# A change to a kernel

A Trainium2 kernel in raw Bass. Each change is traced through the code before it is run; then its result is given, and at the end why.

## The inputs

The reference program's inputs, by name, type and shape:

~~~text
x: float32 [128, 32, 512]
itok_B_78_3631: int32 [128]
itok_B_0_15: int32 [128]
itok_B_2_6: int32 [128]
L0_cond_log_dt: float32 [32]
L0_cond_C: float32 [32, 64, 2]
L0_cond_log_A_real: float32 [32, 64]
L0_cond_A_imag: float32 [32, 64]
L0_cond_D: float32 [32]
L1_cond_weights: float32 [16, 32, 32]
L2_cond_weights: float32 [16, 32, 32]
L3_cond_W_gate: float32 [1376, 512]
L3_cond_W_up: float32 [1376, 512]
L3_cond_W_down: float32 [512, 1376]
L3_cond_A_gate: float32 [1, 16, 16, 512]
L3_cond_B_gate: float32 [1, 16, 1376, 16]
L3_cond_A_up: float32 [1, 16, 16, 512]
L3_cond_B_up: float32 [1, 16, 1376, 16]
L3_cond_A_down: float32 [1, 16, 16, 1376]
L3_cond_B_down: float32 [1, 16, 512, 16]
~~~

## The kernel

This version passes the check below. Parts that the changes do not touch are left out, as marked.

~~~python
import math
from contextlib import ExitStack
import concourse.bass as bass
from concourse import mybir
ALU = mybir.AluOpType
ACT = mybir.ActivationFunctionType
F32 = mybir.dt.float32
F32R = mybir.dt.float32r
I32 = mybir.dt.int32
SP, ACTE = mybir.EngineType.SP, mybir.EngineType.Activation
B, C, T = 128, 32, 512
NS = 64
NCOND = 16
F = 1376
NA, RANK = 16, 16
P = 128
KT = T // P
FT = -(-F // P)
FTAIL = F - (FT - 1) * P
FP = FT * P
UI, UN = 32, T // 32
GB = P // C
NG = 2
BB = NG * GB
TB = BB * C
NBLK = B // BB
WGU = 2 * KT * FP
TN = GB * C
NT = B // GB
PAIRS = ((8, 11), (0, 4), (4, 8))
FW = {q: min(b * P, F) - a * P for q, (a, b) in enumerate(PAIRS)}
NAG = 2 * GB * RANK
KW = 2 * F + NAG
OFF_U = F + NAG
NAD = GB * RANK
DW = NAD + T + NAD
DH = (NAD + T) // 2
WA, WAD, WB, WBD = RANK * 2 * KT, RANK * FT, FT * 2 * P, T
WDJ = ((0, 4), (4, 8), (8, 11))
NW = 2 * KT + len(WDJ)
ROUND = 12582912.0
PIC = 3.1415925
# ... lines 43 to 46 left out
K_ID, K_BLK = 0, 128
K_N = 384
K_T, K_PU, K_PV, K_S = 0, 512, 528, 560
K_PN = 568
NTP = 4
NUW = 6
NWE, NUE, NUF = 6, 10, 14
NW_KF, NW_T, NW_MLP = 4, 40, 30
UCOLS, VCOLS = C * UN, C * UI
X_SB = UCOLS
X_SBH = UCOLS + C
X_V = UCOLS + 2 * C
X_COS = X_V + VCOLS
X_CB = X_COS + UCOLS
X_N = X_CB + C
def cond_resid_kernel(nc, xT, x, lens, idx, ssm, dskip, cst, cstp, w1t, w2, wall, ta, tad, tb, tbd, out):
    kpad = nc.dram_tensor("kpad", (C, P + T), F32, kind="Internal").ap()
    x1p = nc.dram_tensor("x1p", (B * C, T), F32, kind="Internal").ap()
    tm_d = nc.dram_tensor("tm_d", (NCOND, C, 2, C), F32, kind="Internal").ap()
    x1p_bct = x1p.rearrange("(b c) t -> b c t", c=C)
    ctx = ExitStack()
    with ctx:
        def sem(name):
            return ctx.enter_context(nc.semaphore(name))
        def sbin(stack):
            return lambda name, shape, dt=F32: stack.enter_context(nc.sbuf_tensor(name, shape, dt))
        ps = ctx.enter_context(nc.psum_tensor("ps", [P, 8, 512], F32))
        gub = [ps[:, n, :] for n in range(4)]
        atp = ps[:, 4, :]
        misc = ps[:, 5, :]
        acc = [ps[:, 6 + n, 0:DH] for n in range(2)]
# ... lines 78 to 80 left out
        def split_buffers(name, shape):
            hi = sbin(ctx)(name + "_hi", shape, F32R)
            with ExitStack() as raw_only:
                raw = sbin(raw_only)(name + "_raw", shape)
            return hi, raw, sbin(ctx)(name + "_lo", shape, F32R)
# ... lines 86 to 93 left out
        wbd = sb("wbd", [P, 2, 2, P], F32R)
# ... lines 95 to 116 left out
        adraw = sb("adraw", [P, GB * WAD])
        x1_hi, xa, x1_lo = split_buffers("x1", [P, T])
        x1s = [x1_hi, x1_lo]
        xb = sb("xb", [P, T])
        prep = ExitStack()
        sb = sbin(prep)
# ... lines 123 to 130 left out
        zer = sb("zer", [C, P])
        kf = sb("kf", [UN, C, UI])
        prep.close()
        conv = ExitStack()
        sb = sbin(conv)
        tr = sb("tr", [P, NTP, 2, T])
        yo = sb("yo", [P, 2, 2, T])
        ux = sb("ux", [P, C // 2 - 2 * NUW, 2, KT * B])
        conv.close()
        sb = sbin(ctx)
        brs.append(sb("braw1", [P, 4 * 2 * P]))
        bst = sb("bst", [P, 2, 4 * 2 * P], F32R)
        bdst = sb("bdst", [P, T], F32R)
        x3n = sb("x3n", [P, 2, T])
        x3s = [sb("x3_hi", [P, KT, TN], F32R), sb("x3_lo", [P, KT, TN], F32R)]
        x3m = sb("x3m", [P, T])
        act_t = sb("act_t", [P, T])
        ats = [sb("at_hi", [P, T], F32R), sb("at_lo", [P, T], F32R)]
        tm = sb("tm", [P, 2, P])
        ts2 = [sb("t_hi", [P, 2, P], F32R), sb("t_lo", [P, 2, P], F32R)]
        tr2 = sb("tr2", [P, 2, P])
        tdm = sb("tdm", [P, P])
        tdr = sb("tdr", [P, P])
        tds = [sb("td_hi", [P, P], F32R), sb("td_lo", [P, P], F32R)]
        outb = sb("outb", [P, T])
        names = """pk cst cstp small lens w12 zer kf kout wm wms tst tt0 tt1 tt2 tt3 x0
            a1 da dch ph tg kuv kps whi wlo wlv y
            ev yst0 yst1 wz msk
            xin xsum x1hi x1lo wbd x3mm x3n x3t x3hi x3lo
            ag aghi aglo ad adhi adlo b0 b1 bhi blo bd bdhi bdlo
            bfree la tm tmt thi2 tlo2 x3k gu silu mul att atv dn ahi alo td tdm tdt tdhi tdlo accd evac ost""".split() + [
            f"wl{n}" for n in range(NW)] + [f"u{q}" for q in range(C // 2)]
        s = {n: sem("s_" + n) for n in names}
        def at(eng, value):
            return value if isinstance(value, int) else eng.snap(value)
        ident = cs[:, K_ID:K_ID + P]
        tvals = csp[:, K_T:K_T + T]
        def u_pair(q):
            return (ub[:, q] if q < NUW else ua[:, q - NUW] if q < 2 * NUW else ux[:, q - 2 * NUW])
        def load_toeplitz(eng, q):
            src = kpad[2 * q:2 * q + 2, 0:T]
            src = bass.AP(src.tensor, src.offset, [[1, P], [P + T, 2], [1, T]])
            eng.dma_start(tr[:, q % NTP], src).then_inc(s[f"tt{q % NTP}"], 16)
        def load_u(eng, q):
            eng.dma_start(u_pair(q), xT[2 * q:2 * q + 2].rearrange("c p w -> p c w")).then_inc(s[f"u{q}"], 16)
        def entries(engine, i, which, count, lo, hi):
            row = ixs[0:1, bass.ds((i * 2 + which) * BB + lo, hi - lo)]
            _, values = nc.values_load_multi_w_load_instructions(row, engines=(engine,), min_val=0, max_val=count - 1)
            return [bass.ds(v, 1) for v in values]
        pu = csp[:, K_PU:K_PU + UN]
        pv = csp[:, K_PV:K_PV + UI]
        def outer(eng, dst, col, powers, n):
            return eng.tensor_tensor(dst.rearrange("p (h n) -> p h n", n=n),
                                     sm[:, col, :].unsqueeze(2).to_broadcast([P, C, n]),
                                     powers.unsqueeze(1).to_broadcast([P, C, n]), ALU.mult)
        def at_end(n):
            return x3s[n][:].rearrange("p k n -> p (k n)")
        def w_part(gate_up, down, n):
            if n < 2 * KT:
                u, k = n // KT, n % KT
                return gate_up[:, k, u * OFF_U:u * OFF_U + F]
            j0, j1 = WDJ[n - 2 * KT]
            return down[:, j0:j1, NAD:NAD + T]
        def w_hbm(n):
            if n < 2 * KT:
                return wall[:, n * FP:n * FP + F]
            j0, j1 = WDJ[n - 2 * KT]
            return wall[:, WGU + j0 * T:WGU + j1 * T].rearrange("p (j t) -> p j t", t=T)
        def ad_slot(tile, p):
            o = (NAD + T) * p
            return tile[:, :, o:o + NAD]
        def ag_view(tile, u):
            o = F + u * NAD
            return tile[:, :, o:o + NAD].rearrange("p k (b r) -> p k b r", r=RANK)
        def ag_from(u):
            return agraw[:].rearrange("p (b r u k) -> p u k b r", b=GB, u=2, k=KT)[:, u]
        def ad_view(tile, p):
            return ad_slot(tile, p).rearrange("p j (b r) -> p j b r", r=RANK)
        def ad_from():
            return adraw[:].rearrange("p (b r j) -> p j b r", b=GB, j=FT)
        def b_view(p, q):
            n = PAIRS[q][1] - PAIRS[q][0]
            return bst[:, (p + q) % 2, 0:n * 2 * P].rearrange("p (u j f) -> p j u f", u=2, f=P)
        def b_from(p, q):
            n = PAIRS[q][1] - PAIRS[q][0]
            return brs[(p + q) % 2][:, 0:n * 2 * P].rearrange("p (j u f) -> p j u f", u=2, f=P)
        block = ctx.enter_context(nc.Block())
        @block.sync
        def _(sp):
# ... lines 220 to 227 left out
            def load_w(n):
                sp.dma_start(w_part(wg_raw, wd_raw, n), w_hbm(n)).then_inc(s[f"wl{n}"], 16)
# ... lines 230 to 236 left out
            def load_wbd(t, e, p):
                if t is not None:
                    sp.wait_ge(s["x3mm"], t)
                for b in range(GB):
                    p0, p1 = b * C, (b + 1) * C
                    sp.dma_start(wbd[p0:p1, p, :, p0:p1].bitcast(F32), tm_d[e[b]].rearrange("a c l d -> (a c) l d")
                                 ).then_inc(s["wbd"], 16)
            def load_x(t):
                row = at(sp, t * TN)
                sp.wait_ge(s["x3mm"], t)
                sp.dma_start(xa[:], x1p[bass.ds(row, TN), :]).then_inc(s["xin"], 16)
                sp.dma_start(xb[:], x[bass.ds(row, TN), :]).then_inc(s["xin"], 16)
            def load_ag(t, e, first=False):
                if not first:
                    sp.wait_ge(s["aglo"], t)
                for b in range(GB):
                    sp.dma_start(agraw[:, b * WA:(b + 1) * WA], ta[e[b]].rearrange("a p w -> (a p) w")
                                 ).then_inc(s["ag"], 16)
            def load_ad(t, e, first=False):
                if not first:
                    sp.wait_ge(s["adlo"], t)
                for b in range(GB):
                    sp.dma_start(adraw[:, b * WAD:(b + 1) * WAD], tad[e[b]].rearrange("a p w -> (a p) w")
                                 ).then_inc(s["ad"], 16)
            def load_b(t, e, p, q, free=None):
                if free is not None:
                    sp.wait_ge(s["blo"], free)
                    sp.sem_inc(s["bfree"], 1)
                o, w = PAIRS[q][0] * 2 * P, (PAIRS[q][1] - PAIRS[q][0]) * 2 * P
                for b in range(GB):
                    rows = tb[e[b], :, o:o + w].rearrange("a k w -> (a k) w")
                    sp.dma_start(brs[(p + q) % 2][b * 2 * RANK:(b + 1) * 2 * RANK, 0:w],
                                 rows.unsqueeze(1).to_broadcast([RANK, 2, w])).then_inc(s[f"b{(p + q) % 2}"], 16)
            def load_bd(t, e, first=False):
                if not first:
                    sp.wait_ge(s["bdlo"], t)
                for b in range(GB):
                    rows = tbd[e[b]].rearrange("a k w -> (a k) w")
                    sp.dma_start(bdraw[b * 2 * RANK:(b + 1) * 2 * RANK, :],
                                 rows.unsqueeze(1).to_broadcast([RANK, 2, T])).then_inc(s["bd"], 16)
            def store_out(t):
                row = at(sp, t * TN)
                sp.wait_ge(s["evac"], t + 1)
                sp.dma_start(out[bass.ds(row, TN), :], outb[:]).then_inc(s["ost"], 16)
            def mix_data(t, e, p):
                load_x(t)
                load_wbd(t - 1, e, p)
            def tile_io(t, p, here, there, mixes, first=False, last=False):
                if not last:
                    load_ag(t + 1, there)
# ... lines 287 to 294 left out
                if not last:
                    load_b(t + 1, there, 1 - p, 1, t * 3 + 3)
                    load_bd(t + 1, there)
            def block_entries(i, last=False):
                return (entries(SP, i, 0, NA, 0, BB), None if last else entries(SP, i + 1, 0, NA, 0, GB),
                        None if last else entries(SP, i + 1, 1, NCOND, 0, BB))
            def block_io(i, of, first=False, last=False):
                here, there, mixes = of
                tile_io(i * 2, 0, here[0:GB], here[GB:], None if last else mixes[0:GB], first=first)
                tile_io(i * 2 + 1, 1, here[GB:], there, None if last else mixes[GB:], last=last)
# ... lines 305 to 317 left out
            def alongside(q):
# ... lines 319 to 323 left out
                if q == NUW + 1:
                    load_wbd(None, mixes[0:GB], 0)
                    sp.dma_start(xb[:], x[0:TN, :]).then_inc(s["x0"], 16)
                if q == NUW + 2:
                    load_ag(0, here[0:GB], True)
# ... lines 329 to 332 left out
                if q == NUW + 5:
                    load_bd(0, here[0:GB], True)
                    sp.wait_ge(s["wbd"], 16 * GB)
                    load_wbd(None, mixes[GB:], 1)
            def to_tile(c):
                sp.dma_start(xa[c:P:C, :], yo[0:GB, c // 2 % 2, c % 2, :]).then_inc(s["x0"], 16)
            def store_y(q):
                sp.dma_start(x1p_bct[:, 2 * q:2 * q + 2, :], yo[:, q % 2]).then_inc(s[f"yst{q % 2}"], 16)
            for q in range(C // 2 - 2):
                sp.wait_ge(s["ev"], 2 * q + 2)
                store_y(q)
                if q + NTP < C // 2:
                    load_toeplitz(sp, q + NTP)
                alongside(q)
            sp.wait_ge(s["ev"], C - 2)
            store_y(C // 2 - 2)
            to_tile(C - 4)
# ... lines 350 to 352 left out
            for b in range(GB):
                sp.dma_start(xa[b * C:b * C + C - 4, :], x1p[b * C:b * C + C - 4, :]).then_inc(s["x0"], 16)
            sp.wait_ge(s["ev"], C - 1)
            to_tile(C - 2)
            sp.wait_ge(s["ev"], C)
            to_tile(C - 1)
            store_y(C // 2 - 1)
# ... lines 360 to 368 left out
            for n, cols in enumerate((slice(0, DH), slice(DH, T))):
                sp.wait_ge(s["evac"], NT + n)
                sp.dma_start(out[(NT - 1) * TN:NT * TN, cols], outb[:, cols]).then_inc(s["ost"], 16)
            sp.wait_ge(s["ost"], 16 * (NT + 1))
        @block.gpsimd
        def _(pool):
            nc.gpsimd.memset(zer[:], 0.0).then_inc(s["zer"], 1)
            nc.gpsimd.memset(wbd[:].bitcast(F32), 0.0).then_inc(s["wz"], 1)
            def w_low(n):
                pool.wait_ge(s["whi"], n + 1)
                nc.gpsimd.tensor_tensor(w_part(wg_lo, wd_lo, n), w_part(wg_raw, wd_raw, n),
                                        w_part(wg_hi, wd_hi, n).bitcast(F32), ALU.subtract).then_inc(s["wlo"], 1)
            pool.wait_ge(s["kf"], 1)
            for n in (0, 1, 2, 3, 4, 5, 8, 9, 10):
                w_low(n)
            sub = nc.gpsimd.tensor_tensor
            def x_sum(t):
                pool.wait_ge(s["xin"], t * 32)
                sub(xa[:], xa[:], xb[:], ALU.add).then_inc(s["xsum"], 1)
            def x1_low(t):
                pool.wait_ge(s["x1hi"], t + 1)
                sub(x1_lo[:], xa[:], x1_hi[:].bitcast(F32), ALU.subtract).then_inc(s["x1lo"], 1)
            def ag_low(t):
                pool.wait_ge(s["aghi"], t + 1)
                for u in range(2):
                    last = sub(ag_view(wg_lo, u), ag_from(u), ag_view(wg_hi, u).bitcast(F32), ALU.subtract)
                last.then_inc(s["aglo"], 1)
            def ad_low(t, p):
                pool.wait_ge(s["adhi"], t + 1)
                sub(ad_view(wd_lo, p), ad_from(), ad_view(wd_hi, p).bitcast(F32), ALU.subtract).then_inc(s["adlo"], 1)
            def b_low(t, p, q):
                pool.wait_ge(s["bhi"], t * 3 + q + 1)
                v = b_view(p, q)
                sub(v, b_from(p, q), v.bitcast(F32), ALU.subtract).then_inc(s["blo"], 1)
            def bd_low(t):
                pool.wait_ge(s["bdhi"], t + 1)
                sub(bdst[:], bdraw[:], bdst[:].bitcast(F32), ALU.subtract).then_inc(s["bdlo"], 1)
            ag_low(0)
            ad_low(0, 0)
            b_low(0, 0, 0)
            def tile_lows(t, p, last=False):
                if not last:
                    x_sum(t + 1)
                    x1_low(t + 1)
                b_low(t, p, 1)
                if not last:
                    ag_low(t + 1)
                b_low(t, p, 2)
                bd_low(t)
                if not last:
                    ad_low(t + 1, 1 - p)
                    b_low(t + 1, 1 - p, 0)
# ... lines 421 to 426 left out
        def _(act):
            def w_high(chunks):
                for n in chunks:
                    act.wait_ge(s[f"wl{n}"], 16)
                    nc.scalar.activation(w_part(wg_hi, wd_hi, n), w_part(wg_raw, wd_raw, n), ACT.Copy
                                         ).then_inc(s["whi"], 1)
# ... lines 433 to 447 left out
            wm3 = wmp.rearrange("c (s d) -> c s d", d=C)
            nc.scalar.activation(wms[:, :, 0, :].bitcast(F32R), wm3, ACT.Copy).then_inc(s["wms"], 1)
            w_high(range(1, NWE))
            act.wait_ge(s["kf"], 1)
# ... lines 452 to 455 left out
            copy = nc.scalar.activation
            def x1_high(t):
                act.wait_ge(s["xsum"], t + 1)
                copy(x1_hi[:], xa[:], ACT.Copy).then_inc(s["x1hi"], 1)
            def x3_copy(t):
                act.wait_ge(s["x3mm"], t + 1)
                copy(x3m[:], misc, ACT.Copy).then_inc(s["x3n"], 1)
            def x3_keep(t, p, free=None):
                act.wait_ge(s["x3n"], t + 1)
                if free is not None:
                    act.wait_ge(s["evac"], free)
                copy(x3n[:, p, :], x3m[:], ACT.Copy).then_inc(s["x3k"], 1)
            def x3_high(t, free=None):
                act.wait_ge(s["x3t"], t + 1)
                if free is not None:
                    act.wait_ge(s["gu"], free)
                copy(x3s[0][:].rearrange("p k n -> p (k n)"), misc, ACT.Copy).then_inc(s["x3hi"], 1)
            def ag_high(t, first=False):
                act.wait_ge(s["ag"], (t + 1) * 16 * GB)
                if not first:
                    act.wait_ge(s["la"], t)
                for u in range(2):
                    last = copy(ag_view(wg_hi, u), ag_from(u), ACT.Copy)
                last.then_inc(s["aghi"], 1)
            def ad_high(t, p, free=None):
                act.wait_ge(s["ad"], (t + 1) * 16 * GB)
                if free is not None:
                    act.wait_ge(s["td"], free)
                copy(ad_view(wd_hi, p), ad_from(), ACT.Copy).then_inc(s["adhi"], 1)
            def b_high(t, p, q, free=None):
                slot = (p + q) % 2
                act.wait_ge(s[f"b{slot}"], (t * 3 + q - slot) * 8 * GB + 16 * GB)
                if free is not None:
                    act.wait_ge(s["gu"], free)
                copy(b_view(p, q), b_from(p, q), ACT.Copy, scale=odd[:, 0:1]).then_inc(s["bhi"], 1)
            def bd_high(t, first=False):
                act.wait_ge(s["bd"], (t + 1) * 16 * GB)
                if not first:
                    act.wait_ge(s["accd"], t)
                copy(bdst[:], bdraw[:], ACT.Copy, scale=odd[:, 0:1]).then_inc(s["bdhi"], 1)
            def silu(t, p, q):
                w = FW[q]
                act.wait_ge(s["gu"], t * 3 + q + 1)
                copy(act_t[:, 0:w], gub[2 * ((p + q) % 2)][:, 0:w], ACT.Silu).then_inc(s["silu"], 1)
            def a_high(t, q, to=None):
                n = PAIRS[q][1] - PAIRS[q][0]
                if q == 0:
                    act.wait_ge(s["att"], t + 1)
                elif to is not None:
                    act.wait_ge(s["att"], NT + 1)
                else:
                    act.wait_ge(s["dn"], t * 2 + q)
                    act.wait_ge(s["atv"], t * 2 + q)
                copy((ats[0] if to is None else to)[:, 0:n * P], atp[:, 0:n * P], ACT.Copy).then_inc(s["ahi"], 1)
            def t_high(t):
                act.wait_ge(s["tmt"], t + 1)
                copy(ts2[0][:], tr2[:], ACT.Copy).then_inc(s["thi2"], 1)
            def td_high(t):
                act.wait_ge(s["tdt"], t + 1)
                copy(tds[0][:], tdr[:], ACT.Copy).then_inc(s["tdhi"], 1)
            ag_high(0, True)
            ad_high(0, 0)
            act.wait_ge(s["msk"], 1)
            nc.scalar.activation(silu1[:], odd[:], ACT.Silu)
            x1_high(0)
            act.wait_ge(s["y"], C)
            act.wait_ge(s["yst0"], 16 * C // 4)
            act.wait_ge(s["yst1"], 16 * C // 4)
            b_high(0, 0, 0)
            x3_copy(0)
            x3_high(0)
            x3_keep(0, 0)
            def tile_act(t, p, first=False, last=False):
                if not first:
                    silu(t - 1, 1 - p, 2)
                if not last:
                    x1_high(t + 1)
                if not first:
                    a_high(t - 1, 2)
                t_high(t)
                if not last:
                    x3_copy(t + 1)
                b_high(t, p, 1, None if first else t * 3)
                silu(t, p, 0)
                if not last:
                    ag_high(t + 1)
                a_high(t, 0)
                if not first:
                    td_high(t - 1)
                b_high(t, p, 2, t * 3 + 1)
                silu(t, p, 1)
                bd_high(t, first)
                if not last:
                    x3_keep(t + 1, 1 - p, None if first else t)
                    ad_high(t + 1, 1 - p, None if first else t)
                    b_high(t + 1, 1 - p, 0, t * 3 + 2)
                a_high(t, 1)
                if not last:
                    x3_high(t + 1, t * 3 + 3)
            tile_act(0, 0, first=True)
            tile_act(1, 1)
            with act.Fori(1, NBLK - 1) as i:
                tile_act(i * 2, 0)
                tile_act(i * 2 + 1, 1)
            tile_act(NT - 2, 0)
            tile_act(NT - 1, 1, last=True)
            silu(NT - 1, 1, 2)
            a_high(NT - 1, 2, at_end(0))
            td_high(NT - 1)
        @block.vector
        def _(dve):
            chain = [0]
            def link(ins):
                chain[0] += 1
                ins.then_inc(s["dch"], 1)
                dve.wait_ge(s["dch"], chain[0])
            V = nc.vector
            def w_low(n):
                dve.wait_ge(s["whi"], n + 1)
                V.tensor_tensor(w_part(wg_lo, wd_lo, n), w_part(wg_raw, wd_raw, n),
                                w_part(wg_hi, wd_hi, n).bitcast(F32), ALU.subtract).then_inc(s["wlv"], 1)
            def v(n):
                return sm[:, n, :]
            DT, EA, A_, BI, TH = 0, 1, 2, 3, 4
            aim, cr, ci = pk[:, 2, :], pk[:, 3, :], pk[:, 4, :]
            dve.wait_ge(s["pk"], 16)
            ek, er, eq, e0 = sm[:, 5:7, :], sm[:, 7:9, :], sm[:, 9:11, :], sm[:, 11:13, :]
            link(V.tensor_scalar(e0, pk[:, 0:2, :], 87.0, -87.0, ALU.min, ALU.max))
            link(V.tensor_scalar(ek, e0, 1.0 / math.log(2.0), ROUND, ALU.mult, ALU.add))
            link(V.tensor_scalar(ek, ek, -ROUND, None, ALU.add))
            link(V.scalar_tensor_tensor(out=er, in0=ek, scalar=-L1, in1=e0, op0=ALU.mult, op1=ALU.add))
# ... lines 587 to 625 left out
            def pair(n):
                return sm[:, n:n + 2, :]
            def twice(a):
                return a.unsqueeze(1).to_broadcast([P, 2, C])
# ... lines 630 to 670 left out
            V.tensor_tensor(wms[:, :, 1, :].bitcast(F32R), wmp.rearrange("c (s d) -> c s d", d=C),
                            wms[:, :, 0, :], ALU.subtract).then_inc(s["wms"], 1)
            for n in range(2):
                dve.wait_ge(s["kps"], n + 1)
# ... lines 675 to 678 left out
            d0 = kf[0:1, :, 0:1].rearrange("i h j -> i (h j)")
            V.tensor_tensor(d0, d0, dsk[:], ALU.add).then_inc(s["kf"], 1)
            link(V.tensor_scalar(atp[:, 2 * P:3 * P], ident, 0.0, None, ALU.mult))
            link(V.tensor_reduce(odd[:], ident.rearrange("p (n e) -> p n e", e=2)[:, :, 1:2], mybir.AxisListType.XY, ALU.add))
# ... lines 683 to 686 left out
            for h in range(C):
# ... lines 688 to 691 left out
                if q >= 2:
                    dve.wait_ge(s[f"yst{q % 2}"], 16 * (q // 2))
                V.tensor_tensor(yo[:, q % 2, h % 2, :], yp[h % 4], mk[:], ALU.mult).then_inc(s["ev"], 1)
            tt = V.tensor_tensor
            def x3_low(t):
                dve.wait_ge(s["x3hi"], t + 1)
                tt(x3s[1][:].rearrange("p k n -> p (k n)"), misc, x3s[0][:].rearrange("p k n -> p (k n)").bitcast(F32),
                   ALU.subtract).then_inc(s["x3lo"], 1)
            def turn(to, of, blocks):
                for i, j in blocks:
                    rows, cols = slice(i * C, (i + 1) * C), slice(j * C, (j + 1) * C)
                    last = V.transpose(to[cols].rearrange("f (k n) -> f k n", n=P)[:, :, rows],
                                       of[rows].rearrange("n (k f) -> n k f", f=P)[:, :, cols])
                return last
            GRID = [(i, j) for i in range(GB) for j in range(GB)]
            def x3_turn(t, part, done=False):
                dve.wait_ge(s["x3n"], t + 1)
                last = turn(misc, x3m[:], part)
                if done:
                    last.then_inc(s["x3t"], 1)
            def a_turn(t, q):
                dve.wait_ge(s["mul"], t * 3 + q + 1)
                turn(atp, act_t[:], GRID).then_inc(s["atv"], 1)
            def t_mask(t, p):
                dve.wait_ge(s["la"], t + 1)
                dup = [2, NAD, 2]
                tt(tm[:].rearrange("p u (n e) -> p u n e", e=2),
                   gub[2 * (p % 2)][:, FW[0]:FW[0] + NAG].rearrange("p (u n) -> p u n", u=2).unsqueeze(3).to_broadcast([P] + dup),
                   mask[:].unsqueeze(1).unsqueeze(3).to_broadcast([P] + dup), ALU.mult).then_inc(s["tm"], 1)
            def t_turn(t):
                dve.wait_ge(s["tm"], t + 1)
                V.transpose(tr2[:].rearrange("p u n -> p (u n)"), tm[:].rearrange("p u n -> p (u n)")
                            ).then_inc(s["tmt"], 1)
            def td_turn(t):
                dve.wait_ge(s["tdm"], t + 1)
                V.transpose(tdr[:], tdm[:]).then_inc(s["tdt"], 1)
            def t_low(t):
                dve.wait_ge(s["thi2"], t + 1)
                tt(ts2[1][:], tr2[:], ts2[0][:].bitcast(F32), ALU.subtract).then_inc(s["tlo2"], 1)
            def act_mul(t, p, q):
                w = FW[q]
                dve.wait_ge(s["silu"], t * 3 + q + 1)
                tt(act_t[:, 0:w], act_t[:, 0:w], gub[2 * ((p + q) % 2) + 1][:, 0:w], ALU.mult).then_inc(s["mul"], 1)
            def a_low(t, q, to=None):
                n = PAIRS[q][1] - PAIRS[q][0]
                hi, lo = to or ats
                dve.wait_ge(s["ahi"], t * 3 + q + 1)
                tt(lo[:, 0:n * P], atp[:, 0:n * P], hi[:, 0:n * P].bitcast(F32), ALU.subtract
                   ).then_inc(s["alo"], 1)
            def td_mask(t, p):
                dve.wait_ge(s["td"], t + 1)
                cols = acc[0][:, 0:NAD] if p == 0 else acc[1][:, DH - NAD:DH]
                dup = [NAD, 2]
                tt(tdm[:].rearrange("p (n e) -> p n e", e=2), cols.unsqueeze(2).to_broadcast([P] + dup),
                   mask[:].unsqueeze(2).to_broadcast([P] + dup), ALU.mult).then_inc(s["tdm"], 1)
            def td_low(t):
                dve.wait_ge(s["tdhi"], t + 1)
                tt(tds[1][:], tdr[:], tds[0][:].bitcast(F32), ALU.subtract).then_inc(s["tdlo"], 1)
            def out_sum(t, p, stored=None):
                dve.wait_ge(s["accd"], t + 1)
                dve.wait_ge(s["x3k"], t + 1)
                if stored is not None:
                    dve.wait_ge(s["ost"], stored)
                cut = DH - NAD if p == 0 else DH
                left = acc[0][:, NAD:DH] if p == 0 else acc[0]
                right = acc[1] if p == 0 else acc[1][:, 0:DH - NAD]
                tt(outb[:, 0:cut], left, x3n[:, p, 0:cut], ALU.add)
                tt(outb[:, cut:T], right, x3n[:, p, cut:T], ALU.add).then_inc(s["evac"], 1)
            dve.wait_ge(s["x0"], 16 * (5 + GB))
            tt(xa[:], xa[:], xb[:], ALU.add).then_inc(s["xsum"], 1)
            dve.wait_ge(s["x1hi"], 1)
            tt(x1_lo[:], xa[:], x1_hi[:].bitcast(F32), ALU.subtract).then_inc(s["x1lo"], 1)
            x3_low(0)
            def tile_dve(t, p, first=False, second=False, last=False):
                if not first:
                    act_mul(t - 1, 1 - p, 2)
                    a_turn(t - 1, 2)
                t_mask(t, p)
                t_turn(t)
                if not first:
                    a_low(t - 1, 2)
                t_low(t)
                if not last:
                    x3_turn(t + 1, GRID[0:8])
                act_mul(t, p, 0)
                if not last:
                    x3_turn(t + 1, GRID[8:16], True)
                if not first:
                    td_mask(t - 1, 1 - p)
                    td_turn(t - 1)
                a_low(t, 0)
                if not first:
                    td_low(t - 1)
                    out_sum(t - 1, 1 - p, None if second else (t - 1) * 16)
                act_mul(t, p, 1)
                a_turn(t, 1)
                a_low(t, 1)
                if not last:
                    x3_low(t + 1)
            tile_dve(0, 0, first=True)
            tile_dve(1, 1, second=True)
            with dve.Fori(1, NBLK - 1) as i:
                tile_dve(i * 2, 0)
                tile_dve(i * 2 + 1, 1)
            tile_dve(NT - 2, 0)
            tile_dve(NT - 1, 1, last=True)
            act_mul(NT - 1, 1, 2)
            a_low(NT - 1, 2, (at_end(0), at_end(1)))
            td_mask(NT - 1, 1)
            td_turn(NT - 1)
            td_low(NT - 1)
            dve.wait_ge(s["x3k"], NT)
            dve.wait_ge(s["ost"], (NT - 1) * 16)
            for n, (bank, cols) in enumerate(((acc[0], slice(0, DH)), (acc[1][:, 0:DH - NAD], slice(DH, T)))):
                dve.wait_ge(s["accd"], NT + n)
                tt(outb[:, cols], bank, x3n[:, 1, cols], ALU.add).then_inc(s["evac"], 1)
        @block.tensor
        def _(pe):
            mm = nc.tensor.matmul
            pe.wait_ge(s["w12"], 32)
            pe.wait_ge(s["cst"], 16)
            idc = cs[0:C, K_ID:K_ID + C]
            for c in range(NCOND):
                o = wmp[:, c * C:(c + 1) * C]
                mm(o, w1s[:, c, :], w2s[:, c, :], start=True, stop=False)
                mm(o, w1s[:, c, :], idc, start=False, stop=False)
                mm(o, idc, w2s[:, c, :], start=False, stop=False)
                last = mm(o, idc, idc, start=False, stop=True)
            last.then_inc(s["wm"], 1)
            pe.wait_ge(s["kuv"], 1)
            for h in range(C):
                n, o = h // (C // 2), h % (C // 2) * UI
                last = mm(kp[n][:, o:o + UI], kk[:, h * UN:(h + 1) * UN],
                          xs[:, X_V + h * UI:X_V + (h + 1) * UI], start=True, stop=True)
                if (h + 1) % (C // 2) == 0:
                    last.then_inc(s["kps"], 1)
            PASSES = ((0, 0), (0, 1), (1, 0))
            def keep_warm(bank, n):
                for _ in range(n):
                    mm(bank[:, 0:2 * P], wg_hi[:, 0, 0:P], wg_hi[:, 0, 0:2 * P], start=True, stop=True)
            pe.wait_ge(s["whi"], 1)
            pe.wait_ge(s["wms"], 2)
            keep_warm(misc, NW_KF)
            pe.wait_ge(s["kf"], 1)
            keep_warm(misc, NW_T)
            for h in range(C):
                q = h // 2
                if h % 2 == 0:
                    pe.wait_ge(s[f"u{q}"], 16)
                    pe.wait_ge(s[f"tt{q % NTP}"], 16 * (q // NTP) + 16)
                if h >= 4:
                    pe.wait_ge(s["ev"], h - 3)
                for c in range(KT):
                    last = mm(yp[h % 4][:, c * P:T], u_pair(q)[:, h % 2, c * P:(c + 1) * P],
                              tr[:, q % NTP, h % 2, 0:T - c * P], start=(c == 0), stop=(c == KT - 1))
                last.then_inc(s["y"], 1)
            wgs = [wg_hi, wg_lo]
            wds = [wd_hi, wd_lo]
            def mix(t, p):
                pe.wait_ge(s["x1hi"], t + 1)
                pe.wait_ge(s["wbd"], (t + 1) * 16 * GB)
                mm(misc, wbd[:, p, 0, :], x1_hi[:], start=True, stop=False)
                mm(misc, wbd[:, p, 1, :], x1_hi[:], start=False, stop=False)
                pe.wait_ge(s["x1lo"], t + 1)
                mm(misc, wbd[:, p, 0, :], x1_lo[:], start=False, stop=True).then_inc(s["x3mm"], 1)
            def chunk(p, q, u):
                bank = gub[2 * ((p + q) % 2) + u]
                w = FW[q]
                o = u * OFF_U + PAIRS[q][0] * P
                n = w + NAG if (q == 0 and u == 0) else w
                for k in range(KT):
                    for a, b in PASSES:
                        last = mm(bank[:, 0:n], x3s[a][:, k, :], wgs[b][:, k, o:o + n],
                                  start=(k == 0 and a + b == 0), stop=False, skip_group_check=True)
                return last
            def lora_b(t, p, q):
                pe.wait_ge(s["blo"], t * 3 + q + 1)
                w = FW[q]
                n = (PAIRS[q][1] - PAIRS[q][0]) * P
                for u in range(2):
                    for a in range(2):
                        last = mm(gub[2 * ((p + q) % 2) + u][:, 0:w], ts2[a][:, u, :],
                                  bst[:, (p + q) % 2, u * n:u * n + w], start=False, stop=(a == 1),
                                  skip_group_check=True)
                last.then_inc(s["gu"], 1)
            def a_turn(t, q):
                pe.wait_ge(s["mul"], t * 3 + q + 1)
                j0, j1 = PAIRS[q]
                for j in range(j0, j1):
                    m = P if j < FT - 1 else FTAIL
                    o = (j - j0) * P
                    last = nc.tensor.transpose(atp[0:m, o:o + P], act_t[:, o:o + m], ident)
                last.then_inc(s["att"], 1)
            def down(t, p, q, blocks=None):
                pe.wait_ge(s["alo"], t * 3 + q + 1)
                j0, j1 = PAIRS[q]
                for j in range(j0, j1) if blocks is None else blocks:
                    m = P if j < FT - 1 else FTAIL
                    for a, b in PASSES:
                        for h in range(2):
                            o = NAD * p + h * DH
                            last = mm(acc[h], ats[a][0:m, (j - j0) * P:(j - j0 + 1) * P], wds[b][0:m, j, o:o + DH],
                                      start=(q == 0 and j == j0 and a + b == 0), stop=False, skip_group_check=True)
                if blocks is None:
                    last.then_inc(s["td" if q == 2 else "dn"], 1)
            def down_half(h, blocks):
                j0 = PAIRS[2][0]
                o = NAD + h * DH
                for j in blocks:
                    for a, b in PASSES:
                        last = mm(acc[h], at_end(a)[:, (j - j0) * P:(j - j0 + 1) * P], wds[b][:, j, o:o + DH],
                                  start=False, stop=False, skip_group_check=True)
                return last
            def lora_b_down(t, p):
                pe.wait_ge(s["tdlo"], t + 1)
                pe.wait_ge(s["bdlo"], t + 1)
                cut = DH - NAD if p == 0 else DH
                left = acc[0][:, NAD:DH] if p == 0 else acc[0]
                right = acc[1] if p == 0 else acc[1][:, 0:DH - NAD]
                for a in range(2):
                    mm(left, tds[a][:], bdst[:, 0:cut], start=False, stop=(a == 1), skip_group_check=True)
                    last = mm(right, tds[a][:], bdst[:, cut:T], start=False, stop=(a == 1), skip_group_check=True)
                last.then_inc(s["accd"], 1)
            keep_warm(atp, NW_MLP)
            mix(0, 0)
            keep_warm(atp, 6)
            pe.wait_ge(s["x3n"], 1)
            for k in range(KT):
                last = nc.tensor.transpose(misc[:, k * P:(k + 1) * P], x3m[:, k * P:(k + 1) * P], ident)
            last.then_inc(s["x3t"], 1)
            keep_warm(atp, 12)
            pe.wait_ge(s["ev"], C)
            pe.wait_ge(s["wlo"], 6)
            pe.wait_ge(s["wlv"], 2)
            def tile_pe(t, p, first=False, last=False):
                pe.wait_ge(s["x3lo"], t + 1)
                pe.wait_ge(s["aglo"], t + 1)
                chunk(p, 0, 0).then_inc(s["la"], 1)
                chunk(p, 0, 1)
                if not last:
                    mix(t + 1, 1 - p)
                if not first:
                    pe.wait_ge(s["mul"], t * 3)
                chunk(p, 1, 0)
                pe.wait_ge(s["tlo2"], t + 1)
                lora_b(t, p, 0)
                if not first:
                    down(t - 1, 1 - p, 2)
                a_turn(t, 0)
                chunk(p, 1, 1)
                if not first:
                    lora_b_down(t - 1, 1 - p)
                lora_b(t, p, 1)
                chunk(p, 2, 0)
                if not first:
                    pe.wait_ge(s["evac"], t)
                else:
                    pe.wait_ge(s["wlo"], 9)
                pe.wait_ge(s["adlo"], t + 1)
                down(t, p, 0)
                chunk(p, 2, 1)
                lora_b(t, p, 2)
                if not last:
                    down(t, p, 1)
            tile_pe(0, 0, first=True)
            tile_pe(1, 1)
            with pe.Fori(1, NBLK - 1) as i:
                tile_pe(i * 2, 0)
                tile_pe(i * 2 + 1, 1)
            tile_pe(NT - 2, 0)
            tile_pe(NT - 1, 1, last=True)
            j0, j1 = PAIRS[1]
            down(NT - 1, 1, 1, range(j0, j0 + 2))
            a_turn(NT - 1, 2)
            down(NT - 1, 1, 1, range(j0 + 2, j1))
            pe.wait_ge(s["alo"], NT * 3)
            j0, j1 = PAIRS[2]
            down_half(1, range(j0, j1)).then_inc(s["td"], 1)
            down_half(0, range(j0, j0 + 2))
            down_half(0, range(j0 + 2, j1))
            pe.wait_ge(s["tdlo"], NT)
            pe.wait_ge(s["bdlo"], NT)
            for bank, cols in ((acc[0], slice(0, DH)), (acc[1][:, 0:DH - NAD], slice(DH, T))):
                for a in range(2):
                    last = mm(bank, tds[a][:], bdst[:, cols], start=False, stop=(a == 1), skip_group_check=True)
                last.then_inc(s["accd"], 1)
def kernel(**inputs):
    import numpy as np
# ... lines 980 to 983 left out
    x = g["x"]
    xT = x.transpose(1, 2, 0).reshape(C, KT, P, B)[:, :, ::-1].transpose(0, 2, 1, 3).reshape(C, P, KT * B)
    def twice(a):
        return np.concatenate([a.T, a.T], axis=0)
# ... lines 988 to 1003 left out
    def hidden(w):
        o = np.zeros((P, KT, FP), np.float32)
        o[:, :, :F] = w.T.reshape(KT, P, F).transpose(1, 0, 2)
        return o.reshape(P, KT * FP)
# ... lines 1008 to 1031 left out
    for name, a in arrays.items():
        a = np.ascontiguousarray(a)
        feeds["in_" + name] = a
        args.append(nc.dram_tensor("in_" + name, a.shape, mb.dt.from_np(a.dtype), kind="ExternalInput").ap())
    args.append(nc.dram_tensor("out_x", (B * C, T), mb.dt.from_np(np.dtype("float32")), kind="ExternalOutput").ap())
# ... lines 1037 to 1040 left out
~~~

## The check

Each version is built for the chip and then run in the instruction-level simulator with its race detector on. The run must end, and the outputs must be finite and agree with the reference within bounds. A version can fail by a data race, a semaphore race, a deadlock, NaN or inf, wrong values, a read of memory that it has not written, or a refusal by the build. The simulator fills memory that was never written with NaN and refuses most reads of bytes that still belong to an earlier tile.

## Change 1, to the kernel above

~~~diff
--- before.py
+++ after.py
@@ -158,11 +158,16 @@
             ev yst0 yst1 wz msk
             xin xsum x1hi x1lo wbd x3mm x3n x3t x3hi x3lo
             ag aghi aglo ad adhi adlo b0 b1 bhi blo bd bdhi bdlo
-            bfree la tm tmt thi2 tlo2 x3k gu silu mul att atv dn ahi alo td tdm tdt tdhi tdlo accd evac ost""".split() + [
+            fsum fhi flo fmm fcp ft fxh fxl bfree la tm tmt thi2 tlo2 x3k gu silu mul att atv dn ahi alo td tdm tdt tdhi tdlo accd evac ost""".split() + [
             f"wl{n}" for n in range(NW)] + [f"u{q}" for q in range(C // 2)]
         s = {n: sem("s_" + n) for n in names}
         def at(eng, value):
             return value if isinstance(value, int) else eng.snap(value)
+        HALF = (slice(0, T // 2), slice(T // 2, T))
+        first_mix = [misc[:, HALF[0]], gub[2][:, HALF[0]]]
+        first_turned = [gub[3][:, HALF[0]], acc[0][:, HALF[0]]]
+        def half_done(n, first_half, whole):
+            return s[first_half if n == 0 else whole]
         ident = cs[:, K_ID:K_ID + P]
         tvals = csp[:, K_T:K_T + T]
         def u_pair(q):
@@ -517,13 +522,20 @@
             ad_high(0, 0)
             act.wait_ge(s["msk"], 1)
             nc.scalar.activation(silu1[:], odd[:], ACT.Silu)
-            x1_high(0)
+            for n, h in enumerate(HALF):
+                act.wait_ge(half_done(n, "fsum", "xsum"), 1)
+                copy(x1_hi[:, h], xa[:, h], ACT.Copy).then_inc(half_done(n, "fhi", "x1hi"), 1)
             act.wait_ge(s["y"], C)
             act.wait_ge(s["yst0"], 16 * C // 4)
             act.wait_ge(s["yst1"], 16 * C // 4)
+            x3h = x3s[0][:].rearrange("p k n -> p (k n)")
+            for n, h in enumerate(HALF):
+                act.wait_ge(half_done(n, "fmm", "x3mm"), 1)
+                copy(x3m[:, h], first_mix[n], ACT.Copy).then_inc(half_done(n, "fcp", "x3n"), 1)
+            for n, h in enumerate(HALF):
+                act.wait_ge(half_done(n, "ft", "x3t"), 1)
+                copy(x3h[:, h], first_turned[n], ACT.Copy).then_inc(half_done(n, "fxh", "x3hi"), 1)
             b_high(0, 0, 0)
-            x3_copy(0)
-            x3_high(0)
             x3_keep(0, 0)
             def tile_act(t, p, first=False, last=False):
                 if not first:
@@ -758,10 +770,16 @@
                 tt(outb[:, 0:cut], left, x3n[:, p, 0:cut], ALU.add)
                 tt(outb[:, cut:T], right, x3n[:, p, cut:T], ALU.add).then_inc(s["evac"], 1)
             dve.wait_ge(s["x0"], 16 * (5 + GB))
-            tt(xa[:], xa[:], xb[:], ALU.add).then_inc(s["xsum"], 1)
-            dve.wait_ge(s["x1hi"], 1)
-            tt(x1_lo[:], xa[:], x1_hi[:].bitcast(F32), ALU.subtract).then_inc(s["x1lo"], 1)
-            x3_low(0)
+            for n, h in enumerate(HALF):
+                tt(xa[:, h], xa[:, h], xb[:, h], ALU.add).then_inc(half_done(n, "fsum", "xsum"), 1)
+            for n, h in enumerate(HALF):
+                dve.wait_ge(half_done(n, "fhi", "x1hi"), 1)
+                tt(x1_lo[:, h], xa[:, h], x1_hi[:, h].bitcast(F32), ALU.subtract
+                   ).then_inc(half_done(n, "flo", "x1lo"), 1)
+            x3h, x3l = [x3s[a][:].rearrange("p k n -> p (k n)") for a in range(2)]
+            for n, h in enumerate(HALF):
+                dve.wait_ge(half_done(n, "fxh", "x3hi"), 1)
+                tt(x3l[:, h], first_turned[n], x3h[:, h].bitcast(F32), ALU.subtract).then_inc(half_done(n, "fxl", "x3lo"), 1)
             def tile_dve(t, p, first=False, second=False, last=False):
                 if not first:
                     act_mul(t - 1, 1 - p, 2)
@@ -854,12 +872,12 @@
                 mm(misc, wbd[:, p, 1, :], x1_hi[:], start=False, stop=False)
                 pe.wait_ge(s["x1lo"], t + 1)
                 mm(misc, wbd[:, p, 0, :], x1_lo[:], start=False, stop=True).then_inc(s["x3mm"], 1)
-            def chunk(p, q, u):
+            def chunk(p, q, u, ks=range(KT)):
                 bank = gub[2 * ((p + q) % 2) + u]
                 w = FW[q]
                 o = u * OFF_U + PAIRS[q][0] * P
                 n = w + NAG if (q == 0 and u == 0) else w
-                for k in range(KT):
+                for k in ks:
                     for a, b in PASSES:
                         last = mm(bank[:, 0:n], x3s[a][:, k, :], wgs[b][:, k, o:o + n],
                                   start=(k == 0 and a + b == 0), stop=False, skip_group_check=True)
@@ -913,20 +931,35 @@
                     last = mm(right, tds[a][:], bdst[:, cut:T], start=False, stop=(a == 1), skip_group_check=True)
                 last.then_inc(s["accd"], 1)
             keep_warm(atp, NW_MLP)
-            mix(0, 0)
-            keep_warm(atp, 6)
-            pe.wait_ge(s["x3n"], 1)
-            for k in range(KT):
-                last = nc.tensor.transpose(misc[:, k * P:(k + 1) * P], x3m[:, k * P:(k + 1) * P], ident)
-            last.then_inc(s["x3t"], 1)
-            keep_warm(atp, 12)
+            pe.wait_ge(s["ev"], C)
+            pe.wait_ge(s["wbd"], 16 * GB)
+            for n, h in enumerate(HALF):
+                pe.wait_ge(half_done(n, "fhi", "x1hi"), 1)
+                mm(first_mix[n], wbd[:, 0, 0, :], x1_hi[:, h], start=True, stop=False)
+                mm(first_mix[n], wbd[:, 0, 1, :], x1_hi[:, h], start=False, stop=False)
+                pe.wait_ge(half_done(n, "flo", "x1lo"), 1)
+                mm(first_mix[n], wbd[:, 0, 0, :], x1_lo[:, h], start=False, stop=True
+                   ).then_inc(half_done(n, "fmm", "x3mm"), 1)
+            for n, h in enumerate(HALF):
+                pe.wait_ge(half_done(n, "fcp", "x3n"), 1)
+                for k in range(2):
+                    last = nc.tensor.transpose(first_turned[n][:, k * P:(k + 1) * P],
+                                               x3m[:, h.start + k * P:h.start + (k + 1) * P], ident)
+                last.then_inc(half_done(n, "ft", "x3t"), 1)
+            keep_warm(atp, 8)
             pe.wait_ge(s["ev"], C)
             pe.wait_ge(s["wlo"], 6)
             pe.wait_ge(s["wlv"], 2)
             def tile_pe(t, p, first=False, last=False):
-                pe.wait_ge(s["x3lo"], t + 1)
                 pe.wait_ge(s["aglo"], t + 1)
-                chunk(p, 0, 0).then_inc(s["la"], 1)
+                if first:
+                    pe.wait_ge(s["fxl"], 1)
+                    chunk(p, 0, 0, range(0, KT // 2))
+                    pe.wait_ge(s["x3lo"], 1)
+                    chunk(p, 0, 0, range(KT // 2, KT)).then_inc(s["la"], 1)
+                else:
+                    pe.wait_ge(s["x3lo"], t + 1)
+                    chunk(p, 0, 0).then_inc(s["la"], 1)
                 chunk(p, 0, 1)
                 if not last:
                     mix(t + 1, 1 - p)
~~~

### Trace

1. Hunks in order.
 - Names: adds eight semaphores (fsum fhi flo fmm fcp ft fxh fxl), `HALF`, `first_mix` (bank 5 and bank 2, columns 0:256), `first_turned` (bank 3 and bank 6, columns 0:256), and `half_done`.
 - ACT: x1_hi, x3m and x3_hi of tile 0 are written in halves; `b_high(0, 0, 0)` moves after them.
 - DVE: the sum, x1_lo and x3_lo of tile 0 are done in halves.
 - `chunk`: gains a `ks` argument.
 - PE: the `ev` wait comes before the first mix; mix and transposes are halved into the new banks; warm-up counts change; `tile_pe` splits its first chunk.

2. Names and shapes. GB=4, NAD=64, DH=(64+512)/2=288, so `acc[0]` is 288 wide and 0:256 fits. Each half is 1 KiB of one bank. The list held 79 plain names, plus 11 `wl` and 16 `u`, which is 106; eight more give 114, under the 256 on the core, of which some are reserved (the Trainium skill, "Trainium Architecture — The Big Picture"). `misc`, `gub` and `acc` exist before use, and `HALF[0].start` is 0.

3. Can PE overwrite a convolution result in banks 2, 3 or 6? The definition of `yp` is not printed. Whatever its banks, PE now runs `pe.wait_ge(s["ev"], C)` before the first half mix, and `ev` reaches 32 only after DVE has read every `yp`. The `kp` readers precede `kf`, which PE awaited earlier. Closed by that wait.

4. Sum and x1 halves. DVE waits x0 ≥ 16*(5+4)=144, writes xa 0:256 (fsum=1), then 256:512 (xsum=1). ACT waits fsum and writes x1_hi 0:256 (fhi=1), then waits xsum and writes 256:512 (x1hi=1). DVE's second sum touches columns that ACT is not reading.

 A suspicion: `split_buffers` frees raw before it allocates lo, so x1_lo lies over xa. Does x1_lo of half 0 destroy something still needed? It covers xa 0:256, whose ACT read ended before fhi, and DVE waits fhi ≥ 1. Half 1 waits x1hi ≥ 1, after ACT read xa 256:512. Elements are 4 bytes on both sides, so halves map onto the same halves. Writing part of lo while another part of raw is still to be read is also what `w_low(n)` does part by part, if `wg` comes from the same helper; the explicit waits here suffice without that.

5. First mix on PE. wbd ≥ 64 matches 16*GB; the next wbd loads follow SP's own wait on 64. Half 0: fhi, two matmuls into bank 5, flo, third matmul, fmm=1. Half 1: x1hi, bank 2, x1lo, x3mm=1. The operands are F32R as before, 256 columns. Each group opens with start and ends with stop in its own bank. Does `load_x(1)`, released by x3mm ≥ 1, overwrite xa too soon? PE matmuls complete in program order (the Trainium skill, "TensorE: Matmul & The Clock Gate"), and PE had awaited fhi, flo, x1hi and x1lo, so every reader of xa and xb is behind x3mm. x1_hi is rewritten only after xsum=2, behind the same chain. Closed.

6. x3m and transposes. ACT waits fmm, reads bank 5 and writes x3m 0:256 (fcp=1) while PE may write bank 2: different banks. Then x3mm, read bank 2, x3n=1. PE waits fcp and transposes x3m columns 0:128 and 128:256 into bank 3; ACT may then be reading bank 2. Then x3n, columns 256:384 and 384:512 into bank 6 while ACT may read bank 3. No pair shares a bank. x3m lies where tr, yo or ux lay; ACT already waited y ≥ 32 and both yst ≥ 128, and x0 (the `to_tile` reads of yo) is behind fmm. Transposes write fp32 and do not accumulate across each other, so a cleared written-bit on the neighbouring 128 columns loses no data.

7. x3 halves. ACT waits ft, copies bank 3 to x3h 0:256 (fxh); waits x3t, copies bank 6 to 256:512 (x3hi). DVE waits fxh and reads bank 3 while ACT may read bank 6; then waits x3hi and reads bank 6. ACT's read of bank 3 finished before fxh, so two readers never meet on one bank. DVE has one PSUM input per instruction, as the Trainium skill requires ("PSUM — Partial Sum Buffer").

8. First chunk. 256 columns of x3 are k=0,1 at TN=128. PE waits fxl and runs k 0..1 into bank 0, then x3lo and k 2..3. `start=(k == 0 and a + b == 0)` holds only for the first matmul, so the second call accumulates; no other group opens in bank 0 between. DVE's write of x3l 256:512 is disjoint from the k 0..1 reads.

9. Reuse of the borrowed banks.
 - Bank 5: `mix(1, 1)` comes after PE awaited fcp, ACT's only read.
 - Bank 2: `chunk(0, 1, 0)` comes after x3n.
 - Bank 3: `chunk(0, 1, 1)` comes after fxl, which follows fxh, so both readers are done.
 - Bank 6: `down(0, 0, 0)` comes after x3lo, which follows x3hi.
 Each begins with a start flag over the whole output, so the transposes' leftovers are overwritten.

10. Counts into tile 1. Each of xsum, x1hi, x1lo, x3mm, x3n, x3t, x3hi and x3lo ends tile 0's setup at 1, as formerly. `x3_copy(1)` waits x3mm ≥ 2, met only by `mix(1, 1)`; `x3_turn(1)` waits x3n ≥ 2; `x3_high(1)` waits x3t ≥ 2, met by DVE's turn. Pool's x_sum(1) raises xsum to 2 only after xin ≥ 32, which follows x3mm, so the increments from two engines are ordered. A middle tile, say t=8, takes the `else` branch with aglo ≥ 9 and x3lo ≥ 9. The last, t=31, is the same.

11. Does `x3_keep(0, 0)` see half 0, given it waits only x3n? ACT had waited ft, which PE raises after waiting fcp, so the first copy is complete. `x3_copy(1)` rewrites x3m after x3t, so the PE reads are done too.

12. Could moving `b_high(0, 0, 0)` close a cycle? It now waits behind fmm, x3mm, ft and x3t; those need PE, which needs ev, wbd, fhi/flo and x0. Pool's b_low(0, 0, 0) is delayed, and x_sum(1) behind it, but the first mix needs neither; aglo comes from ag_low(0), earlier on Pool. On SP some lines are left out (alongside, tile_io). All x0 transfers are issued before the last `store_y`, whose yst1 count ACT already needed before b_high in the old order, so no SP wait on bhi or blo can stand in front of them. The cycle does not form.

13. Warm-up. `keep_warm(atp, 8)` writes bank 4 columns 0:256 only; ACT and DVE touch atp next after `la`, `att` or `mul`, behind later PE work. The repeated `ev` wait is met at once.

14. Forecast: no fault found. The riskiest new access is bank 3, read by ACT and DVE and rewritten by `chunk(0, 1, 1)`; `pe.wait_ge(s["fxl"], 1)` closes it, with `pe.wait_ge(s["x3lo"], 1)` doing the same for bank 6. Values stay the same sums in the same layout, so a pass is expected.

Verdict before the run: it passes the check (chance of passing: 92 in 100).

### Result

The version passed the check.

## Why change 1 passed

A near version failed with a data race:

~~~text
PsumBankConflict: PSUM bank conflict (core 0): Activation READ(ps) and the earlier PE WRITE(ps) both use PSUM bank 5, partitions 0-31, and nothing orders them: the earlier instruction is PE instruction #304 and engine Activation is only synchronized with PE instructions through #301.
Prior Instruction I-3365 :  PE Matmult wait:S[s_x1lo]>=1 out=[dt.float32@ps_set+2816:[[4096, 128], [1, 256]]] in=[dt.float32r@x1_lo_set+256:[[512, 128], [1, 256]], dt.float32r@wbd_set:[[512, 128], [1, 128]]] start_tensor_calc=False stop_tensor_calc=True tile_size=(128, 128) tile_position=(0, 0)  update:S[s_x3mm]++1
[cut]
~~~

From that version to this one (the hunks that bear on the fault; one other is left out):

~~~diff
--- before.py
+++ after.py
@@ -165,4 +165,6 @@
             return value if isinstance(value, int) else eng.snap(value)
         HALF = (slice(0, T // 2), slice(T // 2, T))
+        first_mix = [misc[:, HALF[0]], gub[2][:, HALF[0]]]
+        first_turned = [gub[3][:, HALF[0]], acc[0][:, HALF[0]]]
         def half_done(n, first_half, whole):
             return s[first_half if n == 0 else whole]
@@ -530,8 +532,8 @@
             for n, h in enumerate(HALF):
                 act.wait_ge(half_done(n, "fmm", "x3mm"), 1)
-                copy(x3m[:, h], misc[:, h], ACT.Copy).then_inc(half_done(n, "fcp", "x3n"), 1)
+                copy(x3m[:, h], first_mix[n], ACT.Copy).then_inc(half_done(n, "fcp", "x3n"), 1)
             for n, h in enumerate(HALF):
                 act.wait_ge(half_done(n, "ft", "x3t"), 1)
-                copy(x3h[:, h], misc[:, h], ACT.Copy).then_inc(half_done(n, "fxh", "x3hi"), 1)
+                copy(x3h[:, h], first_turned[n], ACT.Copy).then_inc(half_done(n, "fxh", "x3hi"), 1)
             b_high(0, 0, 0)
             x3_keep(0, 0)
@@ -930,16 +932,18 @@
                 last.then_inc(s["accd"], 1)
             keep_warm(atp, NW_MLP)
+            pe.wait_ge(s["ev"], C)
             pe.wait_ge(s["wbd"], 16 * GB)
             for n, h in enumerate(HALF):
                 pe.wait_ge(half_done(n, "fhi", "x1hi"), 1)
-                mm(misc[:, h], wbd[:, 0, 0, :], x1_hi[:, h], start=(n == 0), stop=False, skip_group_check=True)
-                mm(misc[:, h], wbd[:, 0, 1, :], x1_hi[:, h], start=False, stop=False, skip_group_check=True)
+                mm(first_mix[n], wbd[:, 0, 0, :], x1_hi[:, h], start=True, stop=False)
+                mm(first_mix[n], wbd[:, 0, 1, :], x1_hi[:, h], start=False, stop=False)
                 pe.wait_ge(half_done(n, "flo", "x1lo"), 1)
-                mm(misc[:, h], wbd[:, 0, 0, :], x1_lo[:, h], start=False, stop=True, skip_group_check=True
+                mm(first_mix[n], wbd[:, 0, 0, :], x1_lo[:, h], start=False, stop=True
                    ).then_inc(half_done(n, "fmm", "x3mm"), 1)
-            for n in range(2):
+            for n, h in enumerate(HALF):
                 pe.wait_ge(half_done(n, "fcp", "x3n"), 1)
-                for k in range(2 * n, 2 * n + 2):
-                    last = nc.tensor.transpose(misc[:, k * P:(k + 1) * P], x3m[:, k * P:(k + 1) * P], ident)
+                for k in range(2):
+                    last = nc.tensor.transpose(first_turned[n][:, k * P:(k + 1) * P],
+                                               x3m[:, h.start + k * P:h.start + (k + 1) * P], ident)
                 last.then_inc(half_done(n, "ft", "x3t"), 1)
             keep_warm(atp, 8)
~~~

The weakest place is the overlap the split creates: ACT copies mix half 0 out of PSUM while PE computes half 1. The rule is in the PSUM page and the message: two engines may not be on one bank and quadrant at once, even in disjoint columns.

`first_mix = [misc[:, HALF[0]], gub[2][:, HALF[0]]]` keeps it, putting half 0 in bank 5 and half 1 in bank 2. ACT waits `fmm`, which orders it after half 0's three matmuls but not after half 1's.

In the near version both halves were `misc[:, h]`. The message names PE #304, writing `ps_set+2816` (5*512+256, so bank 5, columns 256:512) and raising `s_x3mm`; Activation is ordered only through #301. That is three earlier, matching half 0's last matmul, which raises `fmm`. The Activation read's details are cut; it is likely `copy(x3m[:, h], misc[:, h], ACT.Copy)` of half 0.

The near version's transposes and x3h copies shared `misc` in the same pattern, so a second conflict is likely there (not run separately). `first_turned` uses banks 3 and 6. The borrowed banks need earlier users gone: `pe.wait_ge(s["ev"], C)` covers the convolution results, though the definition of `yp` is left out.

The trace in hindsight. The forecast was right. Step 6 decided it: ACT reads bank 5 "while PE may write bank 2: different banks", and likewise banks 3 and 6 for the transposes; the near version's message shows the first of these pairings, an ACT read against PE's half 1 mix write, failing when one bank serves both halves. Recounted: 79+11+16+8=114 semaphores, x0 at 144, yst at 128, acc 288 wide; all hold. Step 3 leans on the left-out `yp` and partly on left-out `kp` readers, and step 12 on left-out SP lines; the pass settles both for the simulator, not the chip.

To carry over. When a PSUM stage is split so one engine evacuates the first half while PE writes the second, check that the halves lie in different banks (or quadrants), since disjoint columns of one bank still conflict; then check that each borrowed bank's earlier readers are awaited.
